# Router logits moved to float32r matmuls with stacked high and low weights, transposed back to token-major, with the low-half sum on GpSimd

A Trainium2 kernel in raw Bass, reviewed for correctness before it was run.

## The reference

~~~python
import numpy as np
import jax
import jax.numpy as jnp
def _softmax(x, axis=-1):
    return jax.nn.softmax(x, axis=axis)
def _gelu(x):
    return jax.nn.gelu(x, approximate=True)
def _silu(x):
    return jax.nn.silu(x)
def _sigmoid(x):
    return jax.nn.sigmoid(x)
def _layernorm(x, axis=-1, eps=1e-05):
    m = jnp.mean(x, axis=axis, keepdims=True)
    v = jnp.var(x, axis=axis, keepdims=True)
    return (x - m) / jnp.sqrt(v + eps)
def _scatter_add(tgt, idx, src, axis=0):
    return tgt.at[idx].add(src)
def _segment_sum(src, seg, n):
    return jax.ops.segment_sum(src, seg, n)
kernel_name = 'mk_seq_preln_d1_jaxref_r4_1eb070'
def setup_inputs(seed: int=0):
    np.random.seed(seed)
    _w = jnp.asarray
    def _L0_attn_setup():
        import jax, jax.numpy as jnp
        import numpy as np
        import math
        B, N, E, D = (4, 2048, 256, 64)
        key = jax.random.key(seed)
        kx, kq, kk, kv, ko = jax.random.split(key, 5)
        x = jax.random.normal(kx, (B, N, E), dtype=jnp.float32)
        wq = jnp.sign(jax.random.normal(kq, (D, E), dtype=jnp.float32)) / math.sqrt(E)
        wk = jnp.sign(jax.random.normal(kk, (D, E), dtype=jnp.float32)) / math.sqrt(E)
        wv = jnp.sign(jax.random.normal(kv, (D, E), dtype=jnp.float32)) / math.sqrt(E)
        wo = jnp.sign(jax.random.normal(ko, (E, D), dtype=jnp.float32)) / math.sqrt(D)
        return {'x': x, 'wq': wq, 'wk': wk, 'wv': wv, 'wo': wo}
    _L0_attn_in = _L0_attn_setup()
    def _L0_ffn_setup():
        import jax, jax.numpy as jnp
        import numpy as np
        from jax import lax
        H = 256
        E = 8
        E_MLP = E - 4
        TOP_K = 2
        I = 128
        KC = 4
        SHARED_SCALE = 1.0
        key = jax.random.key(seed)
        ks = jax.random.split(key, 8)
        B, S = (4, 1024)
        s_h = 1.0 / np.sqrt(H)
        s_i = 1.0 / np.sqrt(I)
        return {'hidden_states': jax.random.normal(ks[0], (B, S, H), dtype=jnp.float32), 'Wr': jax.random.normal(ks[1], (H, E), dtype=jnp.float32) * s_h, 'router_bias': jnp.zeros((E,), dtype=jnp.float32), 'Wg': jax.random.normal(ks[2], (E_MLP, H, I), dtype=jnp.float32) * s_h, 'Wu': jax.random.normal(ks[3], (E_MLP, H, I), dtype=jnp.float32) * s_h, 'Wd': jax.random.normal(ks[4], (E_MLP, I, H), dtype=jnp.float32) * s_i, 'conv_w': jax.random.normal(ks[5], (KC, 1, H), dtype=jnp.float32) * (1.0 / np.sqrt(KC)), 'conv_b': jnp.zeros((H,), dtype=jnp.float32)}
    _L0_ffn_in = _L0_ffn_setup()
    _d = {'L0_attn_x': _L0_attn_in['x'], 'L0_attn_wq': _L0_attn_in['wq'], 'L0_attn_wk': _L0_attn_in['wk'], 'L0_attn_wv': _L0_attn_in['wv'], 'L0_attn_wo': _L0_attn_in['wo'], 'L0_ffn_Wr': _L0_ffn_in['Wr'], 'L0_ffn_router_bias': _L0_ffn_in['router_bias'], 'L0_ffn_Wg': _L0_ffn_in['Wg'], 'L0_ffn_Wu': _L0_ffn_in['Wu'], 'L0_ffn_Wd': _L0_ffn_in['Wd'], 'L0_ffn_conv_w': _L0_ffn_in['conv_w'], 'L0_ffn_conv_b': _L0_ffn_in['conv_b']}
    _x0 = _d['L0_attn_x']
    _d['L0_attn_x'] = jax.random.normal(jax.random.fold_in(jax.random.key(seed), 1), (8, 2048, 256), dtype=_x0.dtype)
    del _x0
    return _d
def reference(L0_attn_x, L0_attn_wq, L0_attn_wk, L0_attn_wv, L0_attn_wo, L0_ffn_Wr, L0_ffn_router_bias, L0_ffn_Wg, L0_ffn_Wu, L0_ffn_Wd, L0_ffn_conv_w, L0_ffn_conv_b):
    def _L0_attn_ref(x, wq, wk, wv, wo):
        import jax, jax.numpy as jnp
        import numpy as np
        import math
        B, N, E, D = (4, 2048, 256, 64)
        Q = jnp.einsum('bne,de->bnd', x, wq)
        K = jnp.einsum('bne,de->bnd', x, wk)
        V = jnp.einsum('bne,de->bnd', x, wv)
        energy = jnp.einsum('bnd,bne->bde', K, V)
        context = jnp.einsum('bnd,bde->bne', Q, energy)
        context = context * jnp.asarray(math.sqrt(3.0 / D), dtype=context.dtype)
        out = jnp.einsum('bnd,ed->bne', context, wo)
        return out
    def _L0_ffn_ref(hidden_states, Wr, router_bias, Wg, Wu, Wd, conv_w, conv_b):
        import jax, jax.numpy as jnp
        import numpy as np
        from jax import lax
        H = 256
        E = 8
        E_MLP = E - 4
        TOP_K = 2
        I = 128
        KC = 4
        SHARED_SCALE = 1.0
        B, S, Hd = hidden_states.shape
        T = B * S
        x = hidden_states.reshape(T, Hd)
        scores = jax.nn.sigmoid(x @ Wr)
        _, idx = lax.top_k(scores + router_bias, TOP_K)
        w = jnp.take_along_axis(scores, idx, axis=-1)
        w = w / (jnp.sum(w, axis=-1, keepdims=True) + 1e-09)
        cw = jnp.zeros((T, E), dtype=x.dtype).at[jnp.arange(T)[:, None], idx].add(w)
        g = jnp.einsum('th,ehi->tei', x, Wg)
        u = jnp.einsum('th,ehi->tei', x, Wu)
        hid = jax.nn.silu(g) * u
        mlp_out = jnp.einsum('tei,eih->teh', hid, Wd)
        routed = jnp.einsum('te,teh->th', cw[:, :E_MLP], mlp_out)
        routed = routed + cw[:, E_MLP:E_MLP + 1] * x
        routed = routed + cw[:, E_MLP + 2:E_MLP + 3] * x
        routed = routed + cw[:, E_MLP + 3:E_MLP + 4] * jax.nn.relu(x)
        routed = routed.reshape(B, S, Hd)
        shared = lax.conv_general_dilated(hidden_states, conv_w, window_strides=(1,), padding=[(KC - 1, 0)], dimension_numbers=('NHC', 'HIO', 'NHC'), feature_group_count=Hd) + conv_b
        return routed + SHARED_SCALE * shared
    x = L0_attn_x
    x = x + _L0_attn_ref(_layernorm(x, axis=-1), L0_attn_wq, L0_attn_wk, L0_attn_wv, L0_attn_wo)
    x = x + _L0_ffn_ref(_layernorm(x, axis=-1), L0_ffn_Wr, L0_ffn_router_bias, L0_ffn_Wg, L0_ffn_Wu, L0_ffn_Wd, L0_ffn_conv_w, L0_ffn_conv_b)
    return x
_drawn_inputs = setup_inputs
def setup_inputs(seed=0):
    import zlib
    import numpy as np
    out = dict(_drawn_inputs(seed))
    spreads = {'L0_ffn_router_bias': (0.0, 0.8), 'L0_ffn_conv_b': (0.0, 0.8)}
    factors = {'L0_ffn_Wr': 8.0,
     'L0_ffn_Wg': 8.0,
     'L0_ffn_Wu': 8.0,
     'L0_ffn_Wd': 8.0,
     'L0_ffn_conv_w': 8.0}
    for name, (base, spread) in spreads.items():
        noise = np.random.default_rng([zlib.crc32(name.encode()), seed]).standard_normal(out[name].shape)
        drawn = base * np.exp(spread * noise) if base else spread * noise
        out[name] = jnp.asarray(drawn.astype(out[name].dtype))
    for name, factor in factors.items():
        out[name] = (out[name] * factor).astype(out[name].dtype)
    return out
~~~

## The kernel before

This version passed the check below.

Parts that the change does not touch are left out, as marked.

~~~python
import math
from contextlib import ExitStack
import concourse.bass as bass
from concourse import mybir
F32 = mybir.dt.float32
F32R = mybir.dt.float32r
U32 = mybir.dt.uint32
ALU = mybir.AluOpType
ACT = mybir.ActivationFunctionType
AXX = mybir.AxisListType.X
P = 128
LAG = {"I": -1, "L": 0, "A": 1, "X": 4, "B": 5, "R": 6, "C": 7, "Y": 8}
UNROLL = 4
EPS_LN = 1e-5
EPS_W = 1e-9
class Step:
    def __init__(self, r, s, groups):
        self.r, self.s, self.groups = r, s, groups
    def on(self, stage):
        return 0 <= UNROLL * self.r + self.s - LAG[stage] < self.groups
    def was_on(self, stage):
        return 0 <= UNROLL * self.r + self.s - 1 - LAG[stage] < self.groups
    def later(self, stage, n):
        return UNROLL * self.r + self.s - LAG[stage] >= n
    def first(self, stage):
        return (self.s - LAG[stage]) % UNROLL == 0
    def last(self, stage):
        return (self.s - LAG[stage]) % UNROLL == UNROLL - 1
    def group(self, stage):
# ... lines 30 to 43 left out
GU_BANK = [k % 3 for k in range(8)]
def program(nc, x, wq, wkT, wvT, woT, wr, rbias, wg, wu, wd, convwb, cw_rows, out):
    T, H = x.shape
    D = wq.shape[0]
    NE = wr.shape[1]
    EM, _, I = wg.shape
    KC = convwb.shape[1] - 1
    HC = H // P
    TG = 4
    GT = TG * P
    NG = T // GT
    SCALE = math.sqrt(3.0 / D)
    assert D == 64 and I == P and HC == 2 and NG % UNROLL == 0
    ROUNDS = (NG + max(LAG.values())) // UNROLL
    x_rows = x.rearrange("(n p) f -> p n f", p=P)
    out_rows = out.rearrange("(n p) f -> p n f", p=P)
    ctx = ExitStack()
    with ctx:
        def sb(name, shape, dt=F32):
            return ctx.enter_context(nc.sbuf_tensor(name, shape, dt))
        def bank(name):
            return ctx.enter_context(nc.psum_tensor(name, [P, 512], F32))
        def sem(name):
            return ctx.enter_context(nc.semaphore(name))
        wq_sb = sb("wq_sb", [D, H])
        wkT_sb = sb("wkT_sb", [P, HC, D])
        wvT_sb = sb("wvT_sb", [P, HC, D])
        woT_sb = sb("woT_sb", [D, H])
        wr_sb = sb("wr_sb", [P, HC, NE])
        wgu_hi = sb("wgu_hi", [P, 2, EM, HC, I], F32R)
        wgu_lo = sb("wgu_lo", [P, 2, EM, HC, I], F32R)
        wd_hi = sb("wd_hi", [P, EM, H], F32R)
        wd_lo = sb("wd_lo", [P, EM, H], F32R)
        conv_w = sb("conv_w", [P, HC, KC + 1])
        bias8 = sb("bias8", [P, NE])
        ident = sb("ident", [P, P])
        iota_u = sb("iota_u", [P, NE], U32)
        iota_f = sb("iota_f", [P, NE])
        eps_ln = sb("eps_ln", [P, TG])
        zero4 = sb("zero4", [P, TG])
        half_neg = sb("half_neg", [P, TG])
        inv_e = sb("inv_e", [P, TG * NE])
        xa = sb("xa", [P, 2, TG, H])
        stats1 = sb("stats1", [P, TG, 6])
# ... lines 88 to 91 left out
        xn = sb("xn", [P, 2, TG, H])
        xnT_hi = sb("xnT_hi", [P, 4, HC, GT], F32R)
        xnT_lo = sb("xnT_lo", [P, 4, HC, GT], F32R)
        gram = sb("gram", [P, 4, P])
        p1 = sb("p1", [P, HC, D])
# ... lines 97 to 99 left out
        m_lo = sb("m_lo", [P, HC, H], F32R)
        acc = sb("acc", [P, 4, TG, H])
        stats2 = sb("stats2", [P, TG, 6])
        mv2 = sb("mv2", [P, TG, 2])
        negm2 = sb("negm2", [P, TG])
        rstd2 = sb("rstd2", [P, TG])
        shift2 = sb("shift2", [P, TG])
        x2 = sb("x2", [P, 2, TG, H])
        PAD = KC - 1
        x2T = sb("x2T", [P, 2, HC, PAD + GT])
        x2T_hi = sb("x2T_hi", [P, 2, HC, GT], F32R)
        x2T_lo = sb("x2T_lo", [P, 2, HC, GT], F32R)
        logits = sb("logits", [P, TG * NE])
        enx = sb("enx", [P, TG * NE])
        den = sb("den", [P, TG * NE])
        score = sb("score", [P, TG, NE])
        biased = sb("biased", [P, TG, NE])
        top8 = sb("top8", [P, TG, 8])
        idx8 = sb("idx8", [P, TG, 8], U32)
        idxf = sb("idxf", [P, TG, 2])
        hot = sb("hot", [P, 2, TG, NE])
        chosen = sb("chosen", [P, TG, NE])
        raw = sb("raw", [P, TG, NE])
        wsum = sb("wsum", [P, TG])
        wsum_eps = sb("wsum_eps", [P, TG])
        winv = sb("winv", [P, TG])
        cw = sb("cw", [P, 2, NE, TG])
        coef = sb("coef", [P, 2, TG])
        cwT = sb("cwT", [EM * TG, P])
        cwb = sb("cwb", [P, 2, EM, GT])
        gate = sb("gate", [P, 2, GT])
        hid = sb("hid", [P, 2, GT])
        hid_hi = sb("hid_hi", [P, 2, GT], F32R)
        hid_lo = sb("hid_lo", [P, 2, GT], F32R)
        conv = sb("conv", [P, HC, GT])
# ... lines 135 to 173 left out
        x1_ready = sem("x1_ready")
        stat2 = sem("stat2")
        aggr2 = sem("aggr2")
        veps2 = sem("veps2")
        rstd2_ready = sem("rstd2_ready")
        shift2_ready = sem("shift2_ready")
        x2_ready = sem("x2_ready")
        x2T_done = sem("x2T_done")
        x2T_ready = sem("x2T_ready")
        x2Thi_ready = sem("x2Thi_ready")
        x2Tlo_ready = sem("x2Tlo_ready")
        halo_ready = sem("halo_ready")
        router_done = sem("router_done")
        logits_ready = sem("logits_ready")
        enx_ready = sem("enx_ready")
        rt = sem("rt")
        cw_ready = sem("cw_ready")
        cwT_done = sem("cwT_done")
        cwT_ready = sem("cwT_ready")
        gu_done = sem("gu_done")
        gate_ready = sem("gate_ready")
        gatew_ready = sem("gatew_ready")
        hid_ready = sem("hid_ready")
        hidhi_ready = sem("hidhi_ready")
        hidlo_ready = [sem(f"hidlo_ready{k}") for k in range(2)]
        down_done = sem("down_done")
# ... lines 200 to 207 left out
        CT = HC * PAD
        N_LOADS = 7 + 2 * EM + 1
        NSPLIT = 3
# ... lines 211 to 216 left out
        def _(sp):
# ... lines 218 to 227 left out
            sp.dma_start(woT_sb[:, :], woT).then_inc(w_loaded, 16)
            sp.dma_start(wr_sb[:, :, :], wr.rearrange("(c p) e -> p c e", p=P)).then_inc(w_loaded, 16)
            sp.dma_start(conv_w[:, :, :], convwb.rearrange("(c p) k -> p c k", p=P)).then_inc(w_loaded, 16)
            sp.dma_start(bias8[:, :], rbias.partition_broadcast(P)).then_inc(w_loaded, 16)
# ... lines 232 to 267 left out
        def _(pe):
# ... lines 269 to 272 left out
            def gate_up(st, k):
                e, w = divmod(k, 2)
                q = st.slot("C", 2)
                if k == 0:
                    pe.wait_ge(x2Tlo_ready, st.before("C", HC, HC))
                if k >= 3:
                    ke, kw = divmod(k - 3, 2)
# ... lines 280 to 284 left out
                for c in range(HC):
                    last = three(ps_gu[GU_BANK[k]][:, :], wgu_hi[:, w, e, c], wgu_lo[:, w, e, c],
                                 x2T_hi[:, q, c], x2T_lo[:, q, c], c == 0, c == HC - 1)
                last.then_inc(gu_done, 1)
            def down(st, stage, e):
                pe.wait_ge(hidlo_ready[e % 2], st.before(stage, EM // 2, e // 2 + 1))
                q = e % 2
                for h in range(2):
# ... lines 293 to 296 left out
                    if h == 0 and e == EM - 1:
                        last.then_inc(y_done, 1)
                last.then_inc(down_done, 1)
            def conv_transpose(st):
                pe.wait_ge(conv_ready, st.before("C", CT, CT))
                if st.later("C", 1):
                    pe.wait_ge(out_ready, st.before("C", 2))
                for h in range(2):
                    for k in range(2):
                        t = 2 * h + k
                        for c in range(HC):
                            at = k * H + c * P
                            last = nc.tensor.matmul(ps_y[h][:, at:at + P], conv[:, c, t * P:(t + 1) * P],
                                                    ident[:, :], is_transpose=True, start=(at == 0), stop=False,
                                                    skip_group_check=True)
                last.then_inc(conv_moved, 1)
            def gram_matrix(st):
                pe.wait_ge(xn_ready, st.before("A", TG, TG))
# ... lines 315 to 317 left out
                for t in range(TG):
# ... lines 319 to 322 left out
                    last = nc.tensor.matmul(ps_gram[:, H:H + P], xn[:, q, t, P:H], xn[:, q, t, P:H],
                                            start=False, stop=stop, skip_group_check=True)
                last.then_inc(gram_done, 1)
            def xn_transpose(st, c):
                pe.wait_ge(xn_ready, st.before("A", TG, TG))
                if c == 1 and st.on("R"):
                    pe.wait_ge(cwT_ready, st.before("R", 1, 1))
                elif st.on("B"):
                    pe.wait_ge(x1_ready, st.before("B", 2, 2 - c))
                elif st.later("A", 1):
                    pe.wait_ge(xnTlo_ready, st.before("A", HC, c - 1))
                for t in range(TG):
                    last = nc.tensor.transpose(ps_sh[c][:, t * P:(t + 1) * P],
                                               xn[:, st.slot("A", 2), t, c * P:(c + 1) * P], ident[:, :])
                last.then_inc(xnT_done, 1)
            def x2_transpose(st, c):
                if st.was_on("A"):
                    pe.wait_ge(xnTlo_ready, st.before("A", HC, c - 1))
                elif c == 0:
                    pe.wait_ge(x1_ready, st.before("B", 2))
                else:
                    pe.wait_ge(cwT_ready, st.before("R"))
                for t in range(TG):
                    if c == 0:
                        pe.wait_ge(x2_ready, st.before("R", TG, t + 1))
                    last = nc.tensor.transpose(ps_sh[c][:, t * P:(t + 1) * P],
                                               x2[:, st.slot("R", 2), t, c * P:(c + 1) * P], ident[:, :])
                last.then_inc(x2T_done, 1)
            def router(st):
                pe.wait_ge(x2T_ready, st.before("R", HC, HC))
                pe.wait_ge(x2Tlo_ready, st.before("R", HC, 1))
                b, q = ps_sh[0], st.slot("R", 2)
                for t in range(TG):
                    for c in range(HC):
                        last = nc.tensor.matmul(b[:, t * NE:(t + 1) * NE],
                                                x2T[:, q, c, PAD + t * P:PAD + (t + 1) * P], wr_sb[:, c],
                                                start=(c == 0), stop=(c == HC - 1))
                last.then_inc(router_done, 1)
            def attention(st, h):
                if h == 0 and st.chain():
                    pe.wait_ge(mlo_out, st.chains(1, 1))
                if h == 0 and st.on("R"):
                    pe.wait_ge(x2Tlo_ready, st.before("R", HC, HC))
                elif h == 0:
                    pe.wait_ge(xnTlo_ready, st.before("A", HC))
                elif st.on("R"):
                    pe.wait_ge(logits_ready, st.before("R", 1, 1))
                else:
                    pe.wait_ge(xnTlo_ready, st.before("A", HC, -1))
                if h == 0:
                    pe.wait_ge(xnTlo_ready, st.before("B", HC, HC))
                b, q = ps_sh[1 - h], st.slot("B", 4)
                for k in range(2):
                    tok = slice((2 * h + k) * P, (2 * h + k + 1) * P)
                    for c in range(HC):
                        last = three(b[:, k * H:(k + 1) * H], xnT_hi[:, q, c, tok], xnT_lo[:, q, c, tok],
                                     m_hi[:, c], m_lo[:, c], c == 0, c == HC - 1)
                last.then_inc(attn_done, 1)
            def weights_transpose(st):
                pe.wait_ge(cw_ready, st.before("R", 1, 1))
                if st.on("B"):
                    pe.wait_ge(x1_ready, st.before("B", 2, 1))
                else:
                    pe.wait_ge(x2Tlo_ready, st.before("R", HC, HC))
                nc.tensor.transpose(ps_sh[1][0:EM * TG, 0:P],
                                    cw[:, st.slot("R", 2), 0:EM].rearrange("p e t -> p (e t)"), ident[:, :])\
                    .then_inc(cwT_done, 1)
            def chain_gramT(st):
                pe.wait_ge(gram_out, st.chains(1, 1))
                nc.tensor.transpose(ps_gram[:, 0:P], gram[:, 1], ident[:, :]).then_inc(gramT_done, 1)
            def chain_p1(st):
                pe.wait_ge(gramT_out, st.chains(1, 1))
                for m, blocks in enumerate((((0, 0), (3, 1)), ((1, 0), (2, 1)))):
                    for n, (b, c) in enumerate(blocks):
                        last = nc.tensor.matmul(ps_gram[:, m * D:(m + 1) * D], gram[:, b], wvT_sb[:, c],
                                                start=(n == 0), stop=(n == len(blocks) - 1))
                last.then_inc(p1_done, 1)
            def chain_et(st):
                pe.wait_ge(p1_out, st.chains(1, 1))
                for c in range(HC):
                    last = nc.tensor.matmul(ps_gram[0:D, 0:D], p1[:, c], wkT_sb[:, c], start=(c == 0),
                                            stop=(c == HC - 1))
                last.then_inc(et_done, 1)
            def chain_f(st):
                nc.tensor.matmul(ps_gram[0:D, 0:H], et[:, :], woT_sb[:, :], start=True, stop=True).then_inc(f_done, 1)
            def chain_m(st):
                pe.wait_ge(f_out, st.chains(1, 1))
                for c in range(HC):
                    last = nc.tensor.matmul(ps_gram[:, c * H:(c + 1) * H], wq_sb[:, c * P:(c + 1) * P], ff[:, :],
                                            start=True, stop=True)
                last.then_inc(m_done, 1)
            pe.wait_ge(ident_ready, 1)
            def body(st):
# ... lines 416 to 428 left out
                if m_on:
                    chain_gramT(st)
                if r_on:
                    x2_transpose(st, 1)
                if m_on:
                    chain_p1(st)
                if c_on:
                    gate_up(st, 2)
                if m_on:
                    chain_et(st)
                if r_on:
                    router(st)
                if m_on:
                    pe.wait_ge(et_out, st.chains(1, 1))
                if c_on:
                    gate_up(st, 3)
                if m_on:
                    chain_f(st)
                if c_on:
                    gate_up(st, 4)
                if m_on:
                    chain_m(st)
                if c_on:
                    conv_transpose(st)
                    down(st, "C", 0)
                if b_on and not m_on:
                    attention(st, 0)
                if c_on:
                    gate_up(st, 5)
# ... lines 458 to 480 left out
        def _(act):
            def copy(dst, src, scale=1.0):
                return nc.scalar.activation(dst, src, ACT.Copy, scale=scale)
            def silu(st, e):
                act.wait_ge(gu_done, st.before("C", 2 * EM, 2 * e + 1))
                if st.later("C", 1) or e > 1:
                    act.wait_ge(hid_ready, st.before("C", EM, e - 1))
                nc.scalar.activation(gate[:, e % 2], ps_gu[GU_BANK[2 * e]][:, :], ACT.Silu)\
                    .then_inc(gate_ready, 1)
            def hid_high(st, e):
                act.wait_ge(hid_ready, st.before("C", EM, e + 1))
                if st.later("C", 1) or e > 1:
                    act.wait_ge(down_done, st.before("C", EM, e - 1))
                copy(hid_hi[:, e % 2], hid[:, e % 2]).then_inc(hidhi_ready, 1)
            def x2T_out(st, c):
                act.wait_ge(x2T_done, st.before("R", HC, c + 1))
                q = st.slot("R", 2)
                if c == 0:
                    if st.later("R", 1):
                        act.wait_ge(halo_ready, st.before("R"))
                    if st.later("R", 2):
                        act.wait_ge(conv_ready, st.before("R", CT, -CT))
                        act.wait_ge(gu_done, st.before("R", 2 * EM, -2 * EM))
                copy(x2T[:, q, c, PAD:PAD + GT], ps_sh[c][:, :]).then_inc(x2T_ready, 1)
                copy(x2T_hi[:, q, c], ps_sh[c][:, :]).then_inc(x2Thi_ready, 1)
            def chain_copy(st, done, count, pairs, out_sem, scale=1.0):
                act.wait_ge(done, count)
                for dst, src in pairs:
                    copy(dst, src, scale).then_inc(out_sem, 1)
            def split_weights():
                act.wait_ge(w_loaded, 16 * N_LOADS)
                copy(wgu_hi[:, 0].rearrange("p e c i -> p (e c i)"), wg_st.rearrange("p e c i -> p (e c i)"))\
                    .then_inc(whi_ready, 1)
                copy(wgu_hi[:, 1].rearrange("p e c i -> p (e c i)"), wu_st.rearrange("p e c i -> p (e c i)"))\
                    .then_inc(whi_ready, 1)
                copy(wd_hi[:, :, :], wd_st).then_inc(whi_ready, 1)
            def xnT_high(st, c):
                act.wait_ge(xnT_done, st.before("A", HC, c + 1))
                copy(xnT_hi[:, st.slot("A", 4), c], ps_sh[c][:, :]).then_inc(xnThi_ready, 1)
            def norm1(st):
                q = st.slot("L", 2)
                act.wait_ge(shift1_ready, st.before("L", 1, 1))
                if st.later("L", 2):
                    act.wait_ge(gram_done, st.before("L", 1, -1))
                    act.wait_ge(xnT_done, st.before("L", HC, -HC))
                for t in range(TG):
                    nc.scalar.activation(xn[:, q, t], xa[:, q, t], ACT.Identity, bias=shift1[:, t:t + 1],
                                         scale=rstd1[:, t:t + 1]).then_inc(xn_ready, 1)
            def norm2(st):
                q = st.slot("B", 2)
                act.wait_ge(shift2_ready, st.before("B", 1, 1))
                if st.later("B", 2):
                    act.wait_ge(relu_added, st.before("B", 1, -1))
                    act.wait_ge(x2T_done, st.before("B", HC, -HC))
                for t in range(TG):
                    nc.scalar.activation(x2[:, q, t], acc[:, st.slot("B", 4), t], ACT.Identity,
                                         bias=shift2[:, t:t + 1], scale=rstd2[:, t:t + 1]).then_inc(x2_ready, 1)
            def body(st):
# ... lines 539 to 544 left out
                if c_on:
                    silu(st, 0)
                if r_on:
                    x2T_out(st, 0)
                if m_on:
                    chain_copy(st, gramT_done, st.chains(1, 1),
                               [(gram[:, 3], ps_gram[:, 0:P])], gramT_out)
                if r_on:
                    x2T_out(st, 1)
                if m_on:
                    chain_copy(st, p1_done, st.chains(1, 1),
                               [(p1[:, :, :], ps_gram[:, 0:HC * D].rearrange("p (c d) -> p c d", c=HC))], p1_out)
                if c_on:
                    silu(st, 1)
                if m_on:
                    chain_copy(st, et_done, st.chains(1, 1), [(et[:, :], ps_gram[0:D, 0:D])], et_out)
                if r_on:
                    act.wait_ge(router_done, st.before("R", 1, 1))
                    if st.later("R", 1):
                        act.wait_ge(enx_ready, st.before("R"))
                    copy(logits[:, :], ps_sh[0][:, 0:TG * NE]).then_inc(logits_ready, 1)
                if m_on:
                    chain_copy(st, f_done, st.chains(1, 1), [(ff[:, :], ps_gram[0:D, 0:H])], f_out, SCALE)
                if c_on:
                    hid_high(st, 0)
                if m_on:
                    chain_copy(st, m_done, st.chains(1, 1),
                               [(m_hi[:, :, :], ps_gram[:, :].rearrange("p (c n) -> p c n", c=HC))], mhi_out)
                if c_on:
                    silu(st, 2)
                    q = st.slot("C", 2)
                    for t in range(TG):
                        act.wait_ge(ident_added, st.before("C", TG, t + 1))
                        nc.scalar.activation(x2[:, q, t], x2[:, q, t], ACT.Relu, scale=cw[:, q, EM + 3, t:t + 1])\
                            .then_inc(relu_ready, 1)
                    hid_high(st, 1)
                if r_on:
                    q = st.slot("R", 2)
                    act.wait_ge(x2T_ready, st.before("R", HC, HC))
                    if st.later("R", 1):
                        act.wait_ge(conv_moved, st.before("R"))
                    for c in range(HC):
                        nc.scalar.activation(conv[:, c], x2T[:, q, c, PAD:PAD + GT], ACT.Identity,
                                             bias=conv_w[:, c, KC:KC + 1], scale=conv_w[:, c, PAD:PAD + 1])\
                            .then_inc(tap_ready, 1)
# ... lines 590 to 594 left out
                if r_on:
                    act.wait_ge(cwT_done, st.before("R", 1, 1))
                    if st.later("R", 1):
                        act.wait_ge(cw_stored, st.before("R", 16))
                    copy(cwT[:, :], ps_sh[1][0:EM * TG, 0:P]).then_inc(cwT_ready, 1)
                if st.on("A") and r_on:
                    xnT_high(st, 0)
# ... lines 602 to 609 left out
        def _(dve):
# ... lines 611 to 625 left out
            def conv_tap(st, n):
                q, k = st.slot("C", 2), PAD - 1 - n
                for c in range(HC):
# ... lines 629 to 632 left out
                    v.scalar_tensor_tensor(conv[:, c], x2T[:, q, c, k:k + GT], conv_w[:, c, k:k + 1],
                                           conv[:, c], ALU.mult, ALU.add).then_inc(conv_ready, 1)
            def norm1_stats(st):
                q = st.slot("L", 2)
# ... lines 637 to 644 left out
            def residual(st, h):
# ... lines 646 to 649 left out
                two = acc[:, q, 2 * h:2 * h + 2].rearrange("p t n -> p (t n)")
                v.tensor_tensor(two, ps_sh[1 - h][:, :], two, ALU.add).then_inc(x1_ready, 1)
            def norm2_stats(st):
                dve.wait_ge(x1_ready, st.before("B", 2, 2))
# ... lines 654 to 660 left out
            RT = 12 + 2 * TG
            def flat(t):
                return t.rearrange("p t e -> p (t e)")
            def route(st):
# ... lines 665 to 668 left out
                def done(ins):
                    issued[0] += 1
                    ins.then_inc(rt, 1)
                dve.wait_ge(enx_ready, st.before("R", 1, 1))
                done(v.tensor_scalar(den[:, :], enx[:, :], 1.0, None, ALU.add))
                after()
# ... lines 675 to 696 left out
                after()
                done(v.tensor_scalar(wsum_eps[:, :], wsum[:, :], EPS_W, None, ALU.add))
                after()
                done(v.reciprocal(winv[:, :], wsum_eps[:, :]))
                after()
                if st.later("R", 2):
                    dve.wait_ge(relu_ready, st.before("R", TG, -TG))
                    dve.wait_ge(cwT_done, st.before("R", 1, -1))
                v.tensor_tensor(cw[:, q].rearrange("p e t -> p t e"), raw[:, :, :],
                                winv[:, :].unsqueeze(2).broadcast_to([P, TG, NE]), ALU.mult).then_inc(cw_ready, 1)
                dve.wait_ge(cw_ready, st.before("R", 1, 1))
                done(v.tensor_tensor(coef[:, q], cw[:, q, EM], cw[:, q, EM + 2], ALU.add))
                assert issued[0] == RT
            def x2T_low(st, c):
                q = st.slot("R", 2)
                dve.wait_ge(x2Thi_ready, st.before("R", HC, c + 1))
                v.tensor_tensor(x2T_lo[:, q, c], ps_sh[c][:, :], x2T_hi[:, q, c].bitcast(F32), ALU.subtract)\
                    .then_inc(x2Tlo_ready, 1)
            def split_weights():
                dve.wait_ge(w_loaded, 16 * N_LOADS)
                dve.wait_ge(whi_ready, NSPLIT)
                for hi, lo, full in ((wgu_hi[:, 0].rearrange("p e c i -> p (e c i)"),
                                      wgu_lo[:, 0].rearrange("p e c i -> p (e c i)"),
                                      wg_st.rearrange("p e c i -> p (e c i)")),
                                     (wgu_hi[:, 1].rearrange("p e c i -> p (e c i)"),
                                      wgu_lo[:, 1].rearrange("p e c i -> p (e c i)"),
                                      wu_st.rearrange("p e c i -> p (e c i)")),
                                     (wd_hi[:, :, :], wd_lo[:, :, :], wd_st)):
                    v.tensor_tensor(lo, full, hi.bitcast(F32), ALU.subtract).then_inc(wlo_ready, 1)
            def output(st, h):
                k = st.slot("Y", 4)
                if h == 0:
                    dve.wait_ge(y_done, st.before("Y", 1, 1))
                else:
                    dve.wait_ge(down_done, st.before("Y", EM, EM))
                dve.wait_ge(relu_added, st.before("Y", 1, 1))
                two = acc[:, k, 2 * h:2 * h + 2].rearrange("p t n -> p (t n)")
                v.tensor_tensor(two, ps_y[h][:, :], two, ALU.add).then_inc(out_ready, 1)
            def body(st):
                c_on, y_on, r_on, b_on, m_on = st.on("C"), st.on("Y"), st.on("R"), st.on("B"), st.chain()
                if st.group("L") == LAG["B"]:
                    split_weights()
                if r_on:
                    q = st.slot("R", 2)
                    if st.later("R", 1):
                        dve.wait_ge(x2T_ready, st.before("R", HC))
                    if st.later("R", 2):
                        dve.wait_ge(conv_ready, st.before("R", CT, -CT))
                    if st.first("R"):
                        v.memset(x2T[:, q, :, 0:PAD], 0.0).then_inc(halo_ready, 1)
                    else:
                        v.tensor_copy(x2T[:, q, :, 0:PAD], x2T[:, 1 - q, :, GT:GT + PAD]).then_inc(halo_ready, 1)
                if c_on:
                    dve.wait_ge(halo_ready, st.before("C", 1, 1))
                    conv_tap(st, 0)
                if st.on("L"):
                    norm1_stats(st)
                if r_on:
                    x2T_low(st, 0)
                if c_on:
                    conv_tap(st, 1)
                if r_on:
                    x2T_low(st, 1)
                if y_on:
                    output(st, 0)
                    output(st, 1)
                if c_on:
                    hidden(st, 0)
                    conv_tap(st, 2)
                    hid_low(st, 0)
                    hidden(st, 1)
                    q = st.slot("C", 2)
                    dve.wait_ge(rt, st.before("C", RT, RT))
                    for t in range(TG):
                        a = acc[:, st.slot("C", 4), t]
                        v.scalar_tensor_tensor(a, x2[:, q, t], coef[:, q, t:t + 1], a, ALU.mult, ALU.add)\
                            .then_inc(ident_added, 1)
                if m_on:
                    dve.wait_ge(mhi_out, st.chains(1, 1))
                    v.tensor_tensor(m_lo[:, :, :], ps_gram[:, :].rearrange("p (c n) -> p c n", c=HC),
                                    m_hi[:, :, :].bitcast(F32), ALU.subtract).then_inc(mlo_out, 1)
                if c_on:
                    dve.wait_ge(relu_ready, st.before("C", TG, TG))
                    k = st.slot("C", 4)
                    v.tensor_tensor(acc[:, k], acc[:, k], x2[:, st.slot("C", 2)], ALU.add).then_inc(relu_added, 1)
                    hidden(st, 2)
                if r_on and c_on:
# ... lines 784 to 794 left out
                if st.on("A"):
                    for c in range(HC):
                        q = st.slot("A", 4)
                        if not r_on:
                            dve.wait_ge(xnT_done, st.before("A", HC, c + 1))
                            v.tensor_copy(xnT_hi[:, q, c], ps_sh[c][:, :]).then_inc(xnThi_ready, 1)
                        dve.wait_ge(xnThi_ready, st.before("A", HC, c + 1))
                        v.tensor_tensor(xnT_lo[:, q, c], ps_sh[c][:, :], xnT_hi[:, q, c].bitcast(F32), ALU.subtract)\
                            .then_inc(xnTlo_ready, 1)
            dve.wait_ge(iota_ready, 1)
            v.tensor_copy(iota_f[:, :], iota_u[:, :]).then_inc(iotaf_ready, 1)
            dve.wait_ge(iotaf_ready, 1)
            steps(body)
        @block.gpsimd
        def _(pool):
            g = nc.gpsimd
            g.memset(ident[:, :], 0.0).then_inc(zeroed, 1)
            pool.wait_ge(zeroed, 1)
            g.affine_select(out=ident[:, :], in_=ident[:, :], compare_op=ALU.not_equal, fill=1.0, base=0,
                            pattern=[[-1, P]], channel_multiplier=1).then_inc(ident_ready, 1)
            g.iota(iota_u[:, :], pattern=[[1, NE]], base=0, channel_multiplier=0).then_inc(iota_ready, 1)
            g.memset(half_neg[:, :], -0.5).then_inc(const_ready, 1)
            g.memset(inv_e[:, :], math.exp(-1.0)).then_inc(const_ready, 1)
            g.memset(eps_ln[:, :], EPS_LN).then_inc(const_ready, 1)
            g.memset(zero4[:, :], 0.0).then_inc(const_ready, 1)
            pool.wait_ge(const_ready, 4)
            def norm_factors(mv, negm, rstd, shift, aggr, aggr_n, veps, veps_n, rstd_ready, rstd_n, ready):
                pool.wait_ge(aggr, aggr_n)
                g.tensor_tensor(mv[:, :, 1], mv[:, :, 1], eps_ln[:, :], ALU.add).then_inc(veps, 1)
                g.tensor_tensor(negm[:, :], zero4[:, :], mv[:, :, 0], ALU.subtract).then_inc(veps, 1)
                pool.wait_ge(veps, veps_n)
                g.tensor_tensor(rstd[:, :], mv[:, :, 1], half_neg[:, :], ALU.pow).then_inc(rstd_ready, 1)
                pool.wait_ge(rstd_ready, rstd_n)
                g.tensor_tensor(shift[:, :], negm[:, :], rstd[:, :], ALU.mult).then_inc(ready, 1)
            def norm1_factors(st):
                if st.on("L"):
                    if st.later("L", 1):
                        pool.wait_ge(xn_ready, st.before("L", TG))
                    norm_factors(mv1, negm1, rstd1, shift1, aggr1, st.before("L", TG, TG), veps1,
                                 st.before("L", 2, 2), rstd1_ready, st.before("L", 1, 1), shift1_ready)
            def gate_weight(st, e):
                q = st.slot("C", 2)
                if e == 0:
                    pool.wait_ge(cwb_loaded[q], st.uses("C", 2, 16, 16))
                pool.wait_ge(gate_ready, st.before("C", EM, e + 1))
                g.tensor_tensor(gate[:, e % 2], gate[:, e % 2], cwb[:, q, e], ALU.mult).then_inc(gatew_ready, 1)
            def hid_low(st, e):
                pool.wait_ge(hidhi_ready, st.before("C", EM, e + 1))
                g.tensor_tensor(hid_lo[:, 1], hid[:, 1], hid_hi[:, 1].bitcast(F32), ALU.subtract)\
                    .then_inc(hidlo_ready[1], 1)
            def body(st):
                c_on, r_on = st.on("C"), st.on("R")
                if not c_on:
                    norm1_factors(st)
                if c_on:
                    gate_weight(st, 0)
                    gate_weight(st, 1)
                if r_on:
                    pool.wait_ge(logits_ready, st.before("R", 1, 1))
                    g.tensor_tensor(enx[:, :], inv_e[:, :], logits[:, :], ALU.pow).then_inc(enx_ready, 1)
                if c_on:
                    gate_weight(st, 2)
                    hid_low(st, 1)
                    norm1_factors(st)
                    gate_weight(st, 3)
                if st.on("B"):
                    if st.later("B", 1):
                        pool.wait_ge(x2_ready, st.before("B", TG))
                    norm_factors(mv2, negm2, rstd2, shift2, aggr2, st.before("B", TG, TG), veps2,
                                 st.before("B", 2, 2), rstd2_ready, st.before("B", 1, 1), shift2_ready)
                if c_on:
                    hid_low(st, 3)
            steps(body)
def kernel(**inputs):
# ... lines 869 to 873 left out
    B, N, H = a["attn_x"].shape
    KC = a["ffn_conv_w"].shape[0]
    EM = a["ffn_Wg"].shape[0]
# ... lines 877 to 890 left out
    for name, v in laid_out.items():
        v = np.ascontiguousarray(v)
        arrays[f"in_{name}"] = v
        args.append(nc.dram_tensor(f"in_{name}", v.shape, mybir.dt.from_np(v.dtype), kind="ExternalInput").ap())
    group = 4 * P
    args.append(nc.dram_tensor("cw_rows", (B * N // group, EM, group), F32, kind="Internal").ap())
    args.append(nc.dram_tensor("out_0", (B * N, H), F32, kind="ExternalOutput").ap())
# ... lines 898 to 901 left out
~~~

## The change

The router's eight small fp32 matmuls per group become four wide float32r matmuls. They use one 128-column stationary tile, `wr2`, that holds the high part of `wr`, its low part and zero padding. The high and low halves of the transposed activations stream through it and accumulate expert-major logits in `ps_sh[0]`. ScalarE evacuates them, TensorE transposes them back to token-major, and GpSimd adds the two eight-column parts before the existing `pow`. DVE now issues both `x2T_low` halves before the second convolution tap so that the router can start sooner.

~~~diff
--- before.py
+++ after.py
@@ -69,8 +69,9 @@
         wkT_sb = sb("wkT_sb", [P, HC, D])
         wvT_sb = sb("wvT_sb", [P, HC, D])
         woT_sb = sb("woT_sb", [D, H])
         wr_sb = sb("wr_sb", [P, HC, NE])
+        wr2 = sb("wr2", [P, HC, P], F32R)
         wgu_hi = sb("wgu_hi", [P, 2, EM, HC, I], F32R)
         wgu_lo = sb("wgu_lo", [P, 2, EM, HC, I], F32R)
         wd_hi = sb("wd_hi", [P, EM, H], F32R)
         wd_lo = sb("wd_lo", [P, EM, H], F32R)
@@ -108,9 +109,11 @@
         PAD = KC - 1
         x2T = sb("x2T", [P, 2, HC, PAD + GT])
         x2T_hi = sb("x2T_hi", [P, 2, HC, GT], F32R)
         x2T_lo = sb("x2T_lo", [P, 2, HC, GT], F32R)
-        logits = sb("logits", [P, TG * NE])
+        logitsT = sb("logitsT", [P, GT])
+        parts = sb("parts", [P, TG, 2 * NE])
+        logits = sb("logits", [P, TG, NE])
         enx = sb("enx", [P, TG * NE])
         den = sb("den", [P, TG * NE])
         score = sb("score", [P, TG, NE])
         biased = sb("biased", [P, TG, NE])
@@ -182,9 +185,13 @@
         x2T_ready = sem("x2T_ready")
         x2Thi_ready = sem("x2Thi_ready")
         x2Tlo_ready = sem("x2Tlo_ready")
         halo_ready = sem("halo_ready")
+        wr_zeroed, wrhi_out, wrlo_out = sem("wr_zeroed"), sem("wrhi_out"), sem("wrlo_out")
         router_done = sem("router_done")
+        logitsT_ready = sem("logitsT_ready")
+        parts_done = sem("parts_done")
+        parts_ready = sem("parts_ready")
         logits_ready = sem("logits_ready")
         enx_ready = sem("enx_ready")
         rt = sem("rt")
         cw_ready = sem("cw_ready")
@@ -348,26 +355,35 @@
                     last = nc.tensor.transpose(ps_sh[c][:, t * P:(t + 1) * P],
                                                x2[:, st.slot("R", 2), t, c * P:(c + 1) * P], ident[:, :])
                 last.then_inc(x2T_done, 1)
             def router(st):
-                pe.wait_ge(x2T_ready, st.before("R", HC, HC))
-                pe.wait_ge(x2Tlo_ready, st.before("R", HC, 1))
+                if st.before("R") == 0:
+                    pe.wait_ge(wrlo_out, 1)
                 b, q = ps_sh[0], st.slot("R", 2)
-                for t in range(TG):
+                for half, x2T_half in enumerate((x2T_hi, x2T_lo)):
+                    if half == 0:
+                        pe.wait_ge(x2Tlo_ready, st.before("R", HC, 1))
+                    else:
+                        pe.wait_ge(x2Tlo_ready, st.before("R", HC, HC))
                     for c in range(HC):
-                        last = nc.tensor.matmul(b[:, t * NE:(t + 1) * NE],
-                                                x2T[:, q, c, PAD + t * P:PAD + (t + 1) * P], wr_sb[:, c],
-                                                start=(c == 0), stop=(c == HC - 1))
+                        last = nc.tensor.matmul(b[:, :], wr2[:, c], x2T_half[:, q, c], start=(half == 0 and c == 0),
+                                                stop=(half == 1 and c == HC - 1), skip_group_check=True)
                 last.then_inc(router_done, 1)
+            def logits_transpose(st):
+                pe.wait_ge(logitsT_ready, st.before("R", 1, 1))
+                for t in range(TG):
+                    last = nc.tensor.transpose(ps_sh[0][:, t * P:(t + 1) * P], logitsT[:, t * P:(t + 1) * P],
+                                               ident[:, :])
+                last.then_inc(parts_done, 1)
             def attention(st, h):
                 if h == 0 and st.chain():
                     pe.wait_ge(mlo_out, st.chains(1, 1))
                 if h == 0 and st.on("R"):
                     pe.wait_ge(x2Tlo_ready, st.before("R", HC, HC))
                 elif h == 0:
                     pe.wait_ge(xnTlo_ready, st.before("A", HC))
                 elif st.on("R"):
-                    pe.wait_ge(logits_ready, st.before("R", 1, 1))
+                    pe.wait_ge(parts_ready, st.before("R", 1, 1))
                 else:
                     pe.wait_ge(xnTlo_ready, st.before("A", HC, -1))
                 if h == 0:
                     pe.wait_ge(xnTlo_ready, st.before("B", HC, HC))
@@ -441,8 +457,10 @@
                 if m_on:
                     pe.wait_ge(et_out, st.chains(1, 1))
                 if c_on:
                     gate_up(st, 3)
+                if r_on:
+                    logits_transpose(st)
                 if m_on:
                     chain_f(st)
                 if c_on:
                     gate_up(st, 4)
@@ -508,8 +526,10 @@
                 for dst, src in pairs:
                     copy(dst, src, scale).then_inc(out_sem, 1)
             def split_weights():
                 act.wait_ge(w_loaded, 16 * N_LOADS)
+                act.wait_ge(wr_zeroed, 1)
+                copy(wr2[:, :, 0:NE], wr_sb[:, :, :]).then_inc(wrhi_out, 1)
                 copy(wgu_hi[:, 0].rearrange("p e c i -> p (e c i)"), wg_st.rearrange("p e c i -> p (e c i)"))\
                     .then_inc(whi_ready, 1)
                 copy(wgu_hi[:, 1].rearrange("p e c i -> p (e c i)"), wu_st.rearrange("p e c i -> p (e c i)"))\
                     .then_inc(whi_ready, 1)
@@ -559,13 +579,17 @@
                 if m_on:
                     chain_copy(st, et_done, st.chains(1, 1), [(et[:, :], ps_gram[0:D, 0:D])], et_out)
                 if r_on:
                     act.wait_ge(router_done, st.before("R", 1, 1))
+                    copy(logitsT[:, :], ps_sh[0][:, :]).then_inc(logitsT_ready, 1)
+                if m_on:
+                    chain_copy(st, f_done, st.chains(1, 1), [(ff[:, :], ps_gram[0:D, 0:H])], f_out, SCALE)
+                if r_on:
+                    act.wait_ge(parts_done, st.before("R", 1, 1))
                     if st.later("R", 1):
-                        act.wait_ge(enx_ready, st.before("R"))
-                    copy(logits[:, :], ps_sh[0][:, 0:TG * NE]).then_inc(logits_ready, 1)
-                if m_on:
-                    chain_copy(st, f_done, st.chains(1, 1), [(ff[:, :], ps_gram[0:D, 0:H])], f_out, SCALE)
+                        act.wait_ge(logits_ready, st.before("R"))
+                    copy(parts[:, :, :], ps_sh[0][:, :].rearrange("p (t n) -> p t n", t=TG)[:, :, 0:2 * NE])\
+                        .then_inc(parts_ready, 1)
                 if c_on:
                     hid_high(st, 0)
                 if m_on:
                     chain_copy(st, m_done, st.chains(1, 1),
@@ -713,8 +737,11 @@
                 v.tensor_tensor(x2T_lo[:, q, c], ps_sh[c][:, :], x2T_hi[:, q, c].bitcast(F32), ALU.subtract)\
                     .then_inc(x2Tlo_ready, 1)
             def split_weights():
                 dve.wait_ge(w_loaded, 16 * N_LOADS)
+                dve.wait_ge(wrhi_out, 1)
+                v.tensor_tensor(wr2[:, :, NE:2 * NE], wr_sb[:, :, :], wr2[:, :, 0:NE].bitcast(F32), ALU.subtract)\
+                    .then_inc(wrlo_out, 1)
                 dve.wait_ge(whi_ready, NSPLIT)
                 for hi, lo, full in ((wgu_hi[:, 0].rearrange("p e c i -> p (e c i)"),
                                       wgu_lo[:, 0].rearrange("p e c i -> p (e c i)"),
                                       wg_st.rearrange("p e c i -> p (e c i)")),
@@ -752,12 +779,11 @@
                 if st.on("L"):
                     norm1_stats(st)
                 if r_on:
                     x2T_low(st, 0)
+                    x2T_low(st, 1)
                 if c_on:
                     conv_tap(st, 1)
-                if r_on:
-                    x2T_low(st, 1)
                 if y_on:
                     output(st, 0)
                     output(st, 1)
                 if c_on:
@@ -812,8 +838,9 @@
             pool.wait_ge(zeroed, 1)
             g.affine_select(out=ident[:, :], in_=ident[:, :], compare_op=ALU.not_equal, fill=1.0, base=0,
                             pattern=[[-1, P]], channel_multiplier=1).then_inc(ident_ready, 1)
             g.iota(iota_u[:, :], pattern=[[1, NE]], base=0, channel_multiplier=0).then_inc(iota_ready, 1)
+            g.memset(wr2[:, :, :].bitcast(F32), 0.0).then_inc(wr_zeroed, 1)
             g.memset(half_neg[:, :], -0.5).then_inc(const_ready, 1)
             g.memset(inv_e[:, :], math.exp(-1.0)).then_inc(const_ready, 1)
             g.memset(eps_ln[:, :], EPS_LN).then_inc(const_ready, 1)
             g.memset(zero4[:, :], 0.0).then_inc(const_ready, 1)
@@ -849,10 +876,16 @@
                 if c_on:
                     gate_weight(st, 0)
                     gate_weight(st, 1)
                 if r_on:
+                    pool.wait_ge(parts_ready, st.before("R", 1, 1))
+                    if st.later("R", 1):
+                        pool.wait_ge(enx_ready, st.before("R"))
+                    g.tensor_tensor(logits[:, :, :], parts[:, :, 0:NE], parts[:, :, NE:2 * NE], ALU.add)\
+                        .then_inc(logits_ready, 1)
                     pool.wait_ge(logits_ready, st.before("R", 1, 1))
-                    g.tensor_tensor(enx[:, :], inv_e[:, :], logits[:, :], ALU.pow).then_inc(enx_ready, 1)
+                    g.tensor_tensor(enx[:, :], inv_e[:, :], logits[:, :, :].rearrange("p t e -> p (t e)"), ALU.pow)\
+                        .then_inc(enx_ready, 1)
                 if c_on:
                     gate_weight(st, 2)
                     hid_low(st, 1)
                     norm1_factors(st)
~~~

## The check

The check is the build for the chip, then a run in the instruction-level simulator with its race detector on. The run must end, and the outputs must be finite and agree with the reference within bounds. The ways it can end:

A. it passes
B. a data race: two accesses to the same memory (SBUF, PSUM or DRAM) that nothing orders, a PSUM bank conflict among them
C. a semaphore race: a wait that different increments can meet, or an increment or clear that is not ordered with a wait and can change what the wait sees
D. deadlock or hang: instructions wait on each other for ever, whether the build finds the cycle, the simulator stops, or the run times out
E. NaN or inf turns up in an output or on the way
F. wrong values: finite, but they differ from the reference by more than the check allows
G. a read of memory that was never written or still holds another tile's data, or an access out of bounds
H. the build refuses the kernel: no space, an operand or instruction that the hardware rules do not allow, or a check of the builder such as low-precision accumulation
I. the chip stops the program with an error

## The review, before the run

**PSUM bank `ps_sh[0]`, the riskiest place.** For group g the sequence is as follows.
- `x2_transpose(st, 0)` writes it. ScalarE reads it twice in `x2T_out` and DVE reads it once in `x2T_low`.
- `router` overwrites it after `pe.wait_ge(x2Tlo_ready, st.before("R", HC, 1))`, which is 2g+1.
- ScalarE copies it to `logitsT`. `logits_transpose` overwrites it after `logitsT_ready` reaches g+1.
- ScalarE reads it into `parts`. `attention(st, 1)` overwrites it after `parts_ready` reaches g+1.

The old wait on `x2T_ready` is gone. The first ScalarE copy, into `x2T`, is now ordered before the router's write only because the second copy follows it on ScalarE. That second copy raises `x2Thi_ready`, DVE waits on it, and `x2Tlo_ready` follows.

`attention(st, 0)` on `ps_sh[1]` relies on the same path. ScalarE is a strict FIFO. The version that passed already needs in-order increments from ScalarE and DVE, for example in the wait for `x2Thi_ready` at 2g+1. This place deserves the least trust, but it appears closed.

**`wr2`.**
- GpSimd zeroes all of it and raises `wr_zeroed`. ScalarE waits, then writes columns 0:8 and raises `wrhi_out`. DVE waits, then writes 8:16 and raises `wrlo_out`. PE waits for that at group 0.
- The split runs at step 5, when `st.group("L") == LAG["B"]` on DVE. The first R step is 6.
- Both readers of `wr_sb` wait for all 16 loads.
- Columns 16:128 are zero, so nothing unwritten or non-finite reaches `logitsT`.

**Accumulation.** Only `half == 0 and c == 0` starts the group. All four matmuls cover 128 partitions by 512 columns, one full bank. Rows 0:8 hold the `wr_hi` products and rows 8:16 the `wr_lo` products, each against high plus low activations.

**Reuse.**
- `logitsT`: its rewrite waits for `router_done` g+1, and PE issues that router after the previous group's transposes.
- `parts`: its rewrite waits for `logits_ready` at g.
- `logits`: its rewrite waits for `enx_ready` at g, and `enx` waits on `logits_ready` g+1 on the same engine.
- `enx`: DVE read it in the previous `route` before the `x2T_low` that starts this chain.
- `x2T_hi` and `x2T_lo`: router reads precede the later gate/up matmuls on PE, and `x2T_out` waits for their `gu_done` two groups on.

**Counts.** `router_done`, `logitsT_ready`, `parts_done`, `parts_ready` and `logits_ready` each rise once per group, from one engine each. Every wait uses g or g+1.

**Deadlock.**
- PE runs router, `et_out`, `gate_up(3)`, `logits_transpose`, `chain_f`, `gate_up(4)`.
- ScalarE runs `silu(1)`, the et copy, the `logitsT` copy, the f copy, the `parts` copy.
- `silu(1)` needs `gate_up(2)`, which precedes the router. `gate_up(3)` needs only `silu(0)`. The f copy comes after the copy that releases `logits_transpose`.
- GpSimd reaches `parts_ready` after gate weights 0 and 1, and neither needs `parts`.
- `x2T_low(st, 1)` before `conv_tap(st, 1)` closes no cycle, since `x2T_out(st, 1)` does not need that tap.

**Shapes and space.** The PSUM view `[P, 4, 128]` cut to 16 columns matches `parts`. New SBUF is about 3.3 KiB per partition, on roughly 185 KiB at most by the visible shapes. Six more semaphores stay below the 256 on the core, of which some are reserved.

**Build.** The F32R matmul shapes match `gate_up`. The novelty is `g.memset(wr2[:, :, :].bitcast(F32), 0.0)`, an F32 write into a tile read as F32R. Zero is exact in either form, but a builder rule on the producer's dtype could object.

**Numerics.** High plus low should keep close to fp32 precision, and all four cross products are summed. Top-2 flips need score gaps near 1e-6, so across 16,384 tokens they stay unlikely. The fp32 transposes use the path `x2_transpose` already uses.

Chances: A 74%, B 8%, C 2%, D 3%, E 1%, F 4%, G 1%, H 6%, I 1%.
Forecast: A.

## The result

The version failed with a data race.

~~~text
RaceCondition: Single-core race (core 0)
READ(x2T_hi) without proper synchronization with prior op WRITE(x2T_hi) which is Activation instruction #42, but this READ is only synchronized with Activation instructions through #40.
Prior Instruction I-6898 : ACT Activation out=[dt.float32r@x2T_hi_set+512:[[2048, 128], [1, 512]]] in=[dt.float32@ps_sh1_set:[[512, 128], [1, 512]], 0, 1, 0] func=ActivationFunctionType.Copy  update:S[x2Thi_ready]++1
Current Instruction I-623 :  PE Matmult out=[dt.float32@ps_sh0_set:[[512, 128], [1, 512]]] in=[dt.float32r@x2T_hi_set+512:[[2048, 128], [1, 512]], dt.float32r@wr2_set+128:[[256, 128], [1, 128]]] start_tensor_calc=False stop_tensor_calc=False tile_size=(128, 128) tile_position=(0, 0) 
~~~

## The repair

A later version passed the same check. Against the failing version:

~~~diff
--- before.py
+++ after.py
@@ -353,26 +353,28 @@
                     if c == 0:
                         pe.wait_ge(x2_ready, st.before("R", TG, t + 1))
                     last = nc.tensor.transpose(ps_sh[c][:, t * P:(t + 1) * P],
                                                x2[:, st.slot("R", 2), t, c * P:(c + 1) * P], ident[:, :])
                 last.then_inc(x2T_done, 1)
             def router(st):
                 if st.before("R") == 0:
                     pe.wait_ge(wrlo_out, 1)
                 b, q = ps_sh[0], st.slot("R", 2)
-                for half, x2T_half in enumerate((x2T_hi, x2T_lo)):
-                    if half == 0:
-                        pe.wait_ge(x2Tlo_ready, st.before("R", HC, 1))
-                    else:
+                pe.wait_ge(x2Tlo_ready, st.before("R", HC, 1))
+                for c in range(HC):
+                    if c == 1:
+                        pe.wait_ge(x2Thi_ready, st.before("R", HC, HC))
+                    nc.tensor.matmul(b[:, :], wr2[:, c], x2T_hi[:, q, c], start=(c == 0), stop=False,
+                                     skip_group_check=True)
+                    if c == 1:
                         pe.wait_ge(x2Tlo_ready, st.before("R", HC, HC))
-                    for c in range(HC):
-                        last = nc.tensor.matmul(b[:, :], wr2[:, c], x2T_half[:, q, c], start=(half == 0 and c == 0),
-                                                stop=(half == 1 and c == HC - 1), skip_group_check=True)
+                    last = nc.tensor.matmul(b[:, :], wr2[:, c], x2T_lo[:, q, c], start=False, stop=(c == HC - 1),
+                                            skip_group_check=True)
                 last.then_inc(router_done, 1)
             def logits_transpose(st):
                 pe.wait_ge(logitsT_ready, st.before("R", 1, 1))
                 for t in range(TG):
                     last = nc.tensor.transpose(ps_sh[0][:, t * P:(t + 1) * P], logitsT[:, t * P:(t + 1) * P],
                                                ident[:, :])
                 last.then_inc(parts_done, 1)
             def attention(st, h):
                 if h == 0 and st.chain():
~~~

## Why

**The fault.** `router` loops over the operand halves on the outside and over the chunks inside: `for half, x2T_half in enumerate((x2T_hi, x2T_lo))`, then `for c in range(HC)`. Its first pass waits only for `pe.wait_ge(x2Tlo_ready, st.before("R", HC, 1))`, which is 2g+1 for group g. It then reads `x2T_hi[:, q, 0]` and also `x2T_hi[:, q, 1]`.

What 2g+1 proves:
- The matching increment comes from `x2T_low(st, 0)` on DVE.
- That call waited for `dve.wait_ge(x2Thi_ready, st.before("R", HC, c + 1))` with c = 0, which is also 2g+1.
- So ScalarE has finished the `x2T_hi` copy of chunk 0. This wait shows nothing about chunk 1, which raises `x2Thi_ready` to 2g+2.

The wait for 2g+2 on `x2Tlo_ready` comes only in the second pass, after both high chunks have been read.

**The message.** `x2T_hi` is `[P, 2, HC, GT]`, so a partition row is 2048 elements and offset 512 is slot 0, chunk 1. `wr2_set+128` is chunk 1 of `wr2`. With both calc flags False, this is the second matmul of the first pass. The prior write reads `ps_sh1_set` and updates `x2Thi_ready`, so it is the second copy of `x2T_out(st, 1)`, #42.

Counting back in ScalarE order where no chain copy falls between, #41 is the `x2T` copy of chunk 1 and #40 is the `x2T_hi` copy of chunk 0. That is as far as 2g+1 reaches. It follows that the removed wait, `x2T_ready` at 2g+2, would not have been enough: it reaches #41 (not run).

Where `m_on` holds together with `r_on`, the gap is covered by accident. PE runs `chain_et` before the router, `chain_et` waits for `p1_out`, and ScalarE makes that copy after `x2T_out(st, 1)`. In other trips the printed lines between `x2_transpose(st, 1)` and `router` show no such wait.

**The repair.** The line that cures the race is `pe.wait_ge(x2Thi_ready, st.before("R", HC, HC))`, placed before the chunk 1 high matmul. Only ScalarE's `x2T_out` raises that semaphore in the printed lines, twice per group, so 2g+2 means the chunk 1 write is complete. This is a true data dependency, not a silenced check. It adds no cycle: ScalarE needs `x2T_done` for chunk 1, and PE issues that transpose before `router`.

The second wait, `x2Tlo_ready` at 2g+2, stays and now sits just before the chunk 1 low matmul. Putting `c` outside is scheduling: both chunk 0 matmuls can now run before the first chunk 1 wait, and the `start` and `stop` flags are rewritten to suit. Adding only the `x2Thi_ready` wait before c == 1 of the high pass, in the old order, should also be enough (not run).

The repair leaves `wr2`, its GpSimd memset, `logits_transpose`, `parts`, the GpSimd add and the moved `x2T_low` as they were. The later version passed with them, so none causes this failure.

**Not settled.** No run shows whether the values came out wrong.

## On a chip

It could do harm: the architecture overview of the Trainium skill says that engines run in parallel and are ordered only by semaphores, so TensorE could read `x2T_hi` chunk 1 before ScalarE has written it. By the code it would then get the data left in that slot two groups earlier, or unset memory on first use, and so wrong logits and possibly wrong expert choices. No chip run is shown, so how often it would happen is not known.

## The review in hindsight

The review forecast a pass and gave B 8%. It quoted the faulty wait, 2g+1 on `x2Tlo_ready`, but tested it only against the PSUM bank: "`router` overwrites it after `pe.wait_ge(x2Tlo_ready, st.before("R", HC, 1))`, which is 2g+1." Its conclusion that the bank is safe holds. It even followed the chain "That second copy raises `x2Thi_ready`, DVE waits on it, and `x2Tlo_ready` follows", but for chunk 1 it applied that path only to `attention(st, 0)` on `ps_sh[1]`, not to the router's operands.

For the operands it wrote "`x2T_hi` and `x2T_lo`: router reads precede the later gate/up matmuls on PE". That covers the next overwrite of the slot. It never asks whether the data had been written before the read.

The code showed the answer. The first pass runs `for c in range(HC)` over `x2T_hi[:, q, c]`, so it reads c = 1, while 2g+1 traces back through `c + 1` in `x2T_low` to the c = 0 copy alone. Writing down the needed count for each of the four matmuls would have exposed the second: it needs `x2Thi_ready` at 2g+2 and had 2g+1. The place it named as least trusted was the bank, not the operand.

## What to carry to other kernels

When a matmul group changes operands or loop order, list for each matmul every chunk it reads and the semaphore count that proves that chunk written, and check that the wait comes before that matmul. A wait met by chunk 0's write does not by itself prove chunk 1 written, even when a later pass of the same loop waits for more. Check producer-before-read separately from reuse of the slot and of the PSUM bank: here both of those held, and the read still raced.
